# A change to a kernel

A Trainium2 kernel in raw Bass. Each change is traced through the code before it is run; then its result is given, and at the end why.

## The inputs

From the reference program:

~~~python
kernel_name = 'mk_flamingo_gated_d4_seqx_r4_e1ae16'
~~~

The reference program's inputs, by name, type and shape:

~~~text
x: float32 [8, 256, 256]
ctx_1024: float32 [8, 77, 256]
mask_BxS2_bf1: bool [8, 77]
g_xattn: float32 [4]
g_ffn: float32 [4]
L0_xattn_fm_w: float32 [16, 16]
L0_xattn_fm_b: float32 [16]
L0_xattn_fc_w: float32 [256, 512]
L0_xattn_fc_b: float32 [256]
L0_ffn_weight: float32 [256, 256]
L1_xattn_Wq: float32 [256, 256]
L1_xattn_bq: float32 [256]
L1_xattn_Wk: float32 [256, 256]
L1_xattn_bk: float32 [256]
L1_xattn_Wv: float32 [256, 256]
L1_xattn_bv: float32 [256]
L1_ffn_W1: float32 [1024, 256]
L1_ffn_b1: float32 [1024]
L1_ffn_W2: float32 [256, 1024]
L1_ffn_b2: float32 [256]
L2_xattn_wq_w: float32 [256, 256]
L2_xattn_wq_b: float32 [256]
L2_xattn_wk_w: float32 [256, 256]
L2_xattn_wk_b: float32 [256]
L2_xattn_wv_w: float32 [256, 256]
L2_xattn_wv_b: float32 [256]
L2_xattn_wo_w: float32 [256, 256]
L2_xattn_wo_b: float32 [256]
L2_ffn_router_w: float32 [8, 256]
L2_ffn_w1: float32 [8, 256, 1024]
L2_ffn_w2: float32 [8, 1024, 256]
L3_xattn_W1: float32 [256, 256]
L3_xattn_b1: float32 [256]
L3_xattn_W2: float32 [256, 256]
L3_xattn_b2: float32 [256]
L3_xattn_gamma: float32 [256]
L3_xattn_beta: float32 [256]
L3_ffn_weights: float32 [256, 256]
L3_ffn_scale: float32 [256]
L3_ffn_bias: float32 [256]
~~~

## The kernel

This version passes the check below. Parts that the changes do not touch are left out, as marked.

~~~python
B, S, D = 8, 256, 256
P = 128
CH = D // P
TT = B * S // P
TB = S // P
KEYS = 77
NK = B * KEYS
HALF = NK // 2
HEADS = 16
HG = 4
GR = HEADS // HG
GK = HG * KEYS
FF = 4 * D
E = 8
# ... lines 15 to 18 left out
PAIRS = B // 2
ITEMS = 2 * GR
# ... lines 21 to 24 left out
def build(nc, a, out, phases=8):
# ... lines 26 to 34 left out
    with ctx:
        def sb(name, shape, dt=f32):
            return ctx.enter_context(nc.sbuf_tensor(name, shape, dt))
        def sem(name):
            return ctx.enter_context(nc.semaphore(name))
# ... lines 40 to 47 left out
            def past(self, n):
                return n + (self.base + 1)
        def shared(name, per_phase):
            s, base, out = counted(name).sem, 0, {}
            for n, k in per_phase.items():
                out[n] = Share(s, base)
                base += k
            return out
        class Chain:
            def __init__(self, eng, s, base=0):
                self.eng, self.s, self.base, self.n = eng, s, base, 0
            def step(self, ins):
                self.n += 1
                ins.then_inc(self.s.sem, 1)
            def settle(self):
                self.eng.wait_ge(self.s.sem, self.s.past(self.base + self.n))
            def link(self, ins):
                self.step(ins)
                self.settle()
        class Tally:
            def __init__(self, s):
                self.sem, self.n = s, 0
            def mark(self, ins):
# ... lines 71 to 78 stand in the diff
        EW = CH * FF
        EARLY = 5
        arena_at = [EARLY * EW]
        def arena(n, parts=P):
            at = arena_at[0]
            arena_at[0] += n
            assert arena_at[0] <= 2 * E * EW
            return experts[0:parts, at:at + n]
        spare_at = [0]
        def spare(n, parts=P):
            at = spare_at[0]
            spare_at[0] += n
            assert spare_at[0] <= EARLY * EW
            return experts[0:parts, at:at + n]
        key1 = spare(CH * NK).rearrange("p (g n) -> p g n", g=CH)
        val1 = spare(B * D, KEYS)
        xna, xng = ([spare(TB * D).rearrange("p (t d) -> p t d", t=TB) for _ in range(2)] for _ in range(2))
# ... lines 96 to 113 stand in the diff
        kb = [arena(GR * GK).rearrange("p (g n) -> p g n", g=GR) for _ in range(2)]
        pr = [arena(TB * GK).rearrange("p (t n) -> p t n", t=TB) for _ in range(2)]
# ... lines 116 to 128 stand in the diff
        kb0, kb1 = (k[:, :, :].rearrange("p g n -> p (g n)") for k in kb)
        xq = [k[:, 0:S].bitcast(bf16).rearrange("p (t d) -> p t d", t=TB) for k in (kb0, kb1)]
        hq = [k[:, S:S + FF // 2].bitcast(bf16) for k in (kb0, kb1)]
        kx = [k[:, 0:GR * 2 * KEYS].rearrange("p (g n) -> p g n", g=GR) for k in (kb0, kb1)]
        stage1 = xkeep[:, 0:8, :].rearrange("p t d -> p (t d)")
        stage2 = xkeep[:, 8:16, :].rearrange("p t d -> p (t d)")
        ident = sb("ident", [P, P])
# ... lines 136 to 139 left out
        xn = [sb(f"xn{i}", [P, TB, D]) for i in range(2)]
        xnT = [sb(f"xnT{i}", [P, CH, S]) for i in range(2)]
        wk = [sb(f"wk{i}", [P, 4, S]) for i in range(2)]
        ptall = sb("ptall", [P, 2 * HG * S + 304])
# ... lines 144 to 150 stand in the diff
        st = [sb(f"st{i}", [P, TB, 6]) for i in range(2)]
        mv = [sb(f"mv{i}", [P, TB, 2]) for i in range(2)]
        rs = [sb(f"rs{i}", [P, TB]) for i in range(2)]
        st_a, mv_a, rs_a = ([sb(f"{n}_a{i}", [P, TB, w]) for i in range(2)] for n, w in (("st", 6), ("mv", 2), ("rs", 1)))
        st_b, mv_b, rs_b = ([sb(f"{n}_b{i}", [P, TB, w]) for i in range(2)] for n, w in (("st", 6), ("mv", 2), ("rs", 1)))
        st_e, mv_e, rs_e = ([sb(f"{n}_e{i}", [P, TB, w]) for i in range(2)] for n, w in (("st", 6), ("mv", 2), ("rs", 1)))
        rs_l = [sb(f"rs_l{i}", [P, TB, 1]) for i in range(2)]
        nm_l, nm_a, nm_b, nm_e = ([sb(f"nm_{n}{i}", [P, TB]) for i in range(2)] for n in "labe")
        ssum = [sb(f"ssum{i}", [P, 8]) for i in range(2)]
        mhalf = sb("mhalf", [P, TB])
        mone = sb("mone", [P, TB])
        sm = sb("sm", [P, 2, 4, 8])
        m8 = [sb(f"m8{i}", [P, 8, 8]) for i in range(2)]
# ... lines 164 to 174 left out
        def rows7(k):
            at = EARLY * EW + 2 * k * TB * D
# ... lines 177 to 179 left out
        rwT = sb("rwT", [P, CH, E])
        lg = [sb(f"lg{i}", [P, TB, E]) for i in range(2)]
        ix = [sb(f"ix{i}", [P, TB, 8], u32) for i in range(2)]
        topv = sb("topv", [P, TT, 2])
        topi = sb("topi", [P, TT, 2])
# ... lines 185 to 207 left out
        ps = [ctx.enter_context(nc.psum_tensor(f"ps{i}", [P, 2, 512], f32)) for i in range(4)]
        def bank(i):
            return ps[i // 2][:, i % 2, :]
# ... lines 211 to 213 left out
        SC = B * GR
        NORMS = (0, 4, 5)
        s_x = sem("s_x")
        s_ctx = sem("s_ctx")
        s_cst = sem("s_cst")
        s_w = {n: sem(f"s_w{n}") for n in (0, 1, 2, 3, 4, 5, 7)}
        s_we = sem("s_we")
# ... lines 221 to 240 stand in the diff
        q_p = shared("q_p", {0: B, 4: B})
        q_s = shared("q_s", {0: 2 * B, 4: 2 * B})
        xb_s = shared("xb_s", {0: B, 4: B})
        kb_s = shared("kb_s", {0: B, 4: 2 * B})
        sc_p = shared("sc_p", {0: SC, 4: SC})
        sc_r = shared("sc_r", {0: SC, 4: SC})
# ... lines 247 to 259 left out
        f_p = shared("f_p", {0: B, 4: TT})
# ... lines 261 to 264 left out
        keep_s = counted("keep_s")
        lg_p = counted("lg_p")
# ... lines 267 to 279 left out
        own_v = Tally(sem("own_v"))
        own_p = Tally(sem("own_p"))
# ... lines 282 to 309 left out
        rt_l = counted("rt_l")
        rt_m = counted("rt_m")
# ... lines 312 to 338 stand in the diff
        val2 = vall[:, 0:B * HEADS * 32].rearrange("p (b h e) -> p b h e", b=B, h=HEADS)
        pair2 = vall[:, 0:B * HEADS * 32].rearrange("p (b c s h e) -> p b c s h e", b=B, c=CH, s=2, h=HG)
        k2 = kall[:, CH:2 * CH, :]
        top_parts = {ITEMS * q + 10 + (0, 4, 5, 6)[m]: 4 * q + m for q in range(PAIRS - 1) for m in range(4)}
# ... lines 343 to 345 left out
        def _(sp):
            xv = a["x"].rearrange("b (t p) d -> p (b t) d", p=P)
            sp.dma_start(ident[:, :], a["ident"]).then_inc(s_ctx, 16)
            sp.dma_start(ctxn[:, :, :], a["ctx"].rearrange("b k d -> k b d")).then_inc(s_ctx, 16)
            for dst, key in ((lower, "lower"), (iota, "iota"), (hsel, "hsel"), (cols, "cols")):
                sp.dma_start(dst[:, :], a[key]).then_inc(s_cst, 16)
            sp.dma_start(graw[:, :], a["g"].partition_broadcast(P)).then_inc(s_cst, 16)
            sp.dma_start(rows, a["rows"].partition_broadcast(KEYS)).then_inc(s_cst, 16)
            sp.dma_start(row0[:, :], a["row0"]).then_inc(s_cst, 16)
            sp.dma_start(fmw[:, :, :], a["fmw"]).then_inc(s_w[0], 16)
            sp.dma_start(gb[:, :, :], a["outb"].partition_broadcast(P)).then_inc(s_w[0], 16)
            sp.dma_start(x[:, :, :], xv).then_inc(s_x, 16)
            sp.dma_start(fcw[:, :, :], a["fcw"].rearrange("(c p) n -> p c n", p=P)).then_inc(s_fcw, 16)
            sp.dma_start(sgw[:, :, :], a["sgw"].rearrange("(c p) n -> p c n", p=P)).then_inc(s_w[1], 16)
            for w, key in ((w1q, "w1q"), (w1k, "w1k"), (w1v, "w1v")):
                sp.dma_start(w[:, :, :], a[key].rearrange("(c p) n -> p c n", p=P)).then_inc(s_w[2], 16)
            sp.dma_start(stage1.rearrange("p (c n) -> p c n", c=CH), a["bw1"].rearrange("(c p) n -> p c n", p=P)).then_inc(s_w[3], 16)
            sp.dma_start(b1bc, a["bb1"].partition_broadcast(P)).then_inc(s_w[3], 16)
            sp.dma_start(b2bc, a["bb2"].partition_broadcast(P)).then_inc(s_w[3], 16)
            for w, key in ((w2q, "w2q"), (w2k, "w2k"), (w2v, "w2v")):
                sp.dma_start(w[:, :, :], a[key].rearrange("(c p) n -> p c n", p=P)).then_inc(s_w[4], 16)
            sp.dma_start(w2o[:, :, :], a["w2o"].rearrange("(c p) n -> p c n", p=P)).then_inc(s_w[4], 16)
            sp.dma_start(mrow8[:, :], a["mask"].partition_broadcast(P)).then_inc(s_w[4], 16)
            sp.dma_start(rwT[:, :, :], a["rw"].rearrange("(c p) n -> p c n", p=P)).then_inc(s_w[5], 16)
            sp.wait_ge(s_seeded, 1)
            if phases >= 3:
                sp.wait_ge(f_p[0].sem, f_p[0].past(B))
                sp.dma_start(stage2.rearrange("p (c n) -> p c n", c=FF // P),
                             a["bw2"].rearrange("(c p) n -> p c n", p=P)).then_inc(s_bw2, 16)
            if phases >= 6:
                def first(e):
                    sp.dma_start(experts[:, e * EW:(e + 1) * EW].rearrange("p (c n) -> p c n", c=CH),
                                 a["ew1"][e].rearrange("(c p) n -> p c n", p=P)).then_inc(s_we, 16)
                def second(e):
# ... lines 380 to 391 stand in the diff
                    sp.dma_start(xs_d[b * S:(b + 1) * S, :].rearrange("(t p) d -> p t d", p=P),
                                 xkeep[:, TB * b:TB * b + TB, :]).then_inc(s_kd, 16)
                sp.wait_ge(s_kd, B * 16)
                for w, key in ((w3a, "w3a"), (w3b, "w3b"), (w3f, "w3f")):
                    sp.dma_start(w, a[key].rearrange("(c p) n -> p c n", p=P)).then_inc(s_w[7], 16)
                sp.dma_start(bc3, a["bc3"].partition_broadcast(P)).then_inc(s_w[7], 16)
                sp.dma_start(xkeep[:, 13:14, :], a["b2"].partition_broadcast(P)).then_inc(s_w[7], 16)
                for u in range(3):
                    sp.wait_ge(s_st[u], MT // 3 * 16)
                yv = yt_d[B * S:3 * B * S, :].rearrange("(k b t p) d -> b p k t d", k=2, b=B, t=TB)
                for b in range(B):
                    if b >= 4:
                        sp.wait_ge(s_y[b % 4], 2 * 16)
                    for k in range(2):
                        sp.dma_start(got[:, b, k, :, :], yv[b][:, k, :, :]).then_inc(s_y[b % 4], 16)
            for b in range(B):
                sp.wait_ge(d8, b + 1)
                sp.dma_start(out[b].rearrange("(t p) d -> p t d", p=P), x[:, TB * b:TB * b + TB, :]).then_inc(s_out, 16)
            sp.wait_ge(s_out, 16 * B)
# ... lines 411 to 424 stand in the diff
            def post_scale(b, eps, means, scale, shift, ready, taken, out, base=0):
                p = b % 2
# ... lines 427 to 429 left out
                n = own_p.mark(nc.gpsimd.tensor_scalar(scale[p][:, :, 0], means[p][:, :, 1], eps, None, ALU.add))
                gp.wait_ge(own_p.sem, n)
                n = own_p.mark(nc.gpsimd.tensor_tensor(scale[p][:, :, 0], scale[p][:, :, 0], mhalf[:, :], ALU.pow))
                gp.wait_ge(own_p.sem, n)
# ... lines 434 to 437 left out
            def lx_scale(b):
                post_scale(b, 1e-5, mv_e, rs_e, nm_e, stat[0].sem, nrm[0].sem, rstd[0].sem, stat[0].past(0))
            def lx_keys(b):
# ... lines 441 to 446 left out
                src = kall[:, :, b * KEYS:(b + 1) * KEYS].unsqueeze(2).broadcast_to([P, GR, 2, KEYS])
# ... lines 448 to 512 left out
            if phases >= 4:
                def top_scale(q):
                    for p in range(2):
                        gp.wait_ge(stat[4].sem, stat[4].past(4 * q + 2 * p + 2))
                        if q:
                            gp.wait_ge(nrm[4].sem, nrm[4].past(2 * q - 1 + p))
                        n = own_p.mark(nc.gpsimd.tensor_scalar(rs_l[p][:, :, 0], mv[p][:, :, 1], 1e-5, None, ALU.add))
                        gp.wait_ge(own_p.sem, n)
                        n = own_p.mark(nc.gpsimd.tensor_tensor(rs_l[p][:, :, 0], rs_l[p][:, :, 0], mhalf[:, :], ALU.pow))
                        gp.wait_ge(own_p.sem, n)
                        for t in range(TB):
# ... lines 524 to 529 stand in the diff
                    b, u = 2 * (i // ITEMS) + i % 2, i % 2
                    gp.wait_ge(sc_r[4].sem, sc_r[4].past(i + 1))
# ... lines 532 to 534 left out
                def top_shift(i):
# ... lines 536 to 538 left out
                    nc.gpsimd.tensor_tensor(dv, dv, mx[u][:, :].unsqueeze(2).broadcast_to([P, TB * HG, KEYS]),
                                            ALU.subtract).then_inc(sc_d.sem, 1)
                    if i + 2 < N4:
                        top_pads(u)
                def top_keys(q, p, c):
                    if q:
                        gp.wait_ge(sc_p[4].sem, sc_p[4].past(ITEMS * q - 5 + 4 * c + p))
                    d2 = kb[p][:, 2 * c:2 * c + 2, :].rearrange("p g (h k) -> p (g h) k", h=HG)
                    at = (2 * q + p) * KEYS
                    src = k2[:, c, at:at + KEYS].unsqueeze(1).broadcast_to([P, 8, KEYS])
                    sel = hsel[:, 4:12].unsqueeze(2).broadcast_to([P, 8, KEYS])
                    nc.gpsimd.tensor_tensor(d2, src, sel, ALU.mult).then_inc(kb_s[4].sem, 1)
                def top_bias(q, p):
                    gp.wait_ge(nrm[4].sem, nrm[4].past(2 * q + p + 1))
                    two = x[:, 4 * q + 2 * p:4 * q + 2 * p + 2, :]
# ... lines 554 to 565 left out
                gp.wait_ge(done[3].sem, done[3].past(TT))
# ... lines 567 to 571 left out
                for k in range(N4 + 2):
# ... lines 573 to 576 left out
                    q, j = k // ITEMS, k % ITEMS
                    if k + 1 < N4:
                        top_mask(k + 1)
                    if k < N4 and j in (4, 5):
                        top_bias(q, j - 4)
                    if q + 1 < PAIRS:
                        if j == 0:
# ... lines 584 to 591 stand in the diff
                                        .broadcast_to([P, 2 * TT, MT]), ALU.mult).then_inc(inv_q, 1)
                gp.wait_ge(s_kd, B * 16)
                gp.wait_ge(keep_s.sem, keep_s.past(B))
# ... lines 595 to 608 left out
            def post_beta(b):
                two = x[:, TB * b:TB * b + TB, :]
                gp.wait_ge(n7, B + b + 1)
                nc.gpsimd.tensor_tensor(two, two, betg.unsqueeze(1).broadcast_to([P, TB, D]), ALU.add).then_inc(bet7, 1)
# ... lines 613 to 639 left out
        def _(ac):
            for s in seeds:
                ac.sem_inc(s, 1)
# ... lines 643 to 653 stand in the diff
                for h in range(2):
                    ac.wait_ge(s_ctp.sem, s_ctp.past(2 * c + h + 1))
                    copy(ctxT[:, c, h * HALF:(h + 1) * HALF], bank(2 * c + h)[:, 0:HALF]).then_inc(s_cta.sem, 1)
# ... lines 657 to 661 left out
            def post_norm(dst, src, scale, shift):
                for t in range(TB):
                    ins = nc.scalar.activation(dst[:, t, :], src[:, t, :], ACT.Identity, bias=shift[:, t:t + 1],
                                               scale=scale[:, t, :])
                return ins
            def lx_norm(b):
                p = b % 2
                ac.wait_ge(rstd[0].sem, rstd[0].past(b + 1))
                if b >= 2:
                    ac.wait_ge(xtp[0].sem, xtp[0].past(b - 1))
                post_norm(xna[p], rows2(b), rs_e[p], nm_e[p]).then_inc(nrm[0].sem, 1)
            def lx_turned(b):
                p = b % 2
                ac.wait_ge(xtp[0].sem, xtp[0].past(b + 1))
# ... lines 676 to 858 left out
            if phases >= 4:
                def top_norm(q, p):
                    ac.wait_ge(rstd[4].sem, rstd[4].past(2 * q + p + 1))
                    if q:
                        ac.wait_ge(xtp[4].sem, xtp[4].past(2 * q - 1 + p))
                    for t in range(TB):
# ... lines 865 to 870 stand in the diff
                        if q:
                            ac.wait_ge(q_p[4].sem, q_p[4].past(2 * q - 1 + p))
                        copy(xnT[p][:, :, :].rearrange("p c s -> p (c s)"), bank(4 + p)).then_inc(xts[4].sem, 1)
# ... lines 874 to 878 left out
                def top_scores(i):
# ... lines 880 to 883 left out
                    nc.scalar.activation(topv8[u][:, :, 0:KEYS].rearrange("p (t h) k -> p t h k", t=TB),
                                         ps[u][:, :, 0:GK].rearrange("p t (h k) -> p t h k", h=HG),
                                         ACT.Copy).then_inc(sc_r[4].sem, 1)
# ... lines 887 to 892 left out
                def top_exp(i):
# ... lines 894 to 898 left out
                    for j in range(8):
                        row = flat(pr[u])[:, j, :]
# ... lines 901 to 914 left out
                ac.wait_ge(done[3].sem, done[3].past(TT))
# ... lines 916 to 922 left out
                for k in range(N4 + 3):
# ... lines 924 to 933 left out
                    if k + 1 < N4:
                        top_scores(k + 1)
                    if 1 <= k < N4 + 1:
                        top_exp(k - 1)
                    if 2 <= k < N4 + 2:
# ... lines 939 to 953 stand in the diff
                ac.wait_ge(routed.sem, routed.past(1))
                def gelu(j):
# ... lines 956 to 958 left out
                    nc.scalar.activation(hidT[j % 2].rearrange("p (v n) -> p v n", v=2), ps[j % 2][:, :, :],
                                         ACT.Gelu).then_inc(m_g.sem, 1)
                def result(j):
# ... lines 962 to 964 left out
                    copy(ysb[j % 3], bank(4)[:, 0:D]).then_inc(m_ys.sem, 1)
# ... lines 966 to 1024 left out
            def post_probs(b):
# ... lines 1026 to 1029 left out
                copy(pt[p][:, 0:S], bank(1)[0:KEYS, S:2 * S]).then_inc(pt7, 1)
# ... lines 1031 to 1048 left out
                    post_turned(k - 2)
                if 0 <= k - 4 < B:
                    post_norm8(k - 4)
# ... lines 1052 to 1081 stand in the diff
            nc.vector.tensor_copy(identb[:, :], ident[:, :]).then_inc(s_set.sem, 1)
            neg = fmw[:, :, :].rearrange("p g (h s e) -> p (g h) s e", h=HG, s=2)[:, :, 1, :]
            nc.vector.tensor_scalar(neg, neg, -1.0, None, ALU.mult).then_inc(s_set.sem, 1)
            nc.vector.tensor_tensor(cols[:, 0:1], cols[:, 0:1], cols[:, 15:16], ALU.mult).then_inc(s_set.sem, 1)
            v0 = vall[:, 0:B * HEADS * 32].rearrange("p (b h e) -> p b h e", b=B, h=HEADS)
            def post_stats(b, src, stats, means, taken, out, base=0):
                p = b % 2
                at = [own_v.mark(nc.vector.bn_stats(stats[p][:, t, :], src[:, t, :])) for t in range(TB)]
                if b >= 2:
                    ve.wait_ge(taken, base + b - 1)
                for t in range(TB):
                    ve.wait_ge(own_v.sem, at[t])
                    ins = nc.vector.bn_aggr(means[p][:, t, :], stats[p][:, t, :])
                ins.then_inc(out, 1)
            def lx_stats(b):
                post_stats(b, rows2(b), st_e, mv_e, rstd[0].sem, stat[0].sem, stat[0].past(0))
# ... lines 1098 to 1183 left out
            def mid_values2(b):
# ... lines 1185 to 1187 left out
                for h in range(2):
                    src, row = (v.rearrange("p (c s h e) -> p c s h e", c=CH, s=2, h=HG)[:, :, h]
# ... lines 1190 to 1213 left out
            def mid_over(b):
                p = b % 2
                ve.wait_ge(ae, b + 1)
                at = 2 * TB * (b // 2 % 2)
# ... lines 1218 to 1220 left out
            def mid_sum_a(b):
# ... lines 1222 to 1224 left out
                at = 2 * TB * (b // 2 % 2) + TB
                for t in range(TB):
                    row = x[:, TB * b + t, :]
# ... lines 1228 to 1261 left out
            def mid_sum_g(b, t):
                ve.wait_ge(go, TB * b + t + 1)
                ve.wait_ge(gbi, b + 1)
                row = x[:, TB * b + t, :]
# ... lines 1266 to 1326 left out
            if phases >= 4:
# ... lines 1328 to 1341 left out
                def drop_least(i):
# ... lines 1343 to 1363 left out
                    for half in range(2):
                        ve.wait_ge(tk_r.sem, tk_r.past(base + half + 5))
# ... lines 1366 to 1377 stand in the diff
                ve.wait_ge(s_w[4], 5 * 16)
                c4 = Chain(ve, prep_v[4])
# ... lines 1380 to 1385 left out
                for k in range(N4 + 2):
                    if k < N4:
# ... lines 1388 to 1426 stand in the diff
                c5.link(nc.vector.tensor_tensor(oh3, iota[:, 0:E].unsqueeze(1).broadcast_to([P, 2 * TT, E]),
                                                topi[:, :, :].rearrange("p t k -> p (t k)").unsqueeze(2)
                                                .broadcast_to([P, 2 * TT, E]), ALU.is_equal))
                c5.link(nc.vector.tensor_tensor(gate2[:, :, 0], topv[:, :, 1], topv[:, :, 0], ALU.subtract))
                lead, own = 8 * 16, slice(8 * 16, 24 * 16)
# ... lines 1432 to 1440 left out
                for k in range(4):
                    src, dst = (sum0, sum1) if k % 2 == 0 else (sum1, sum0)
# ... lines 1443 to 1549 left out
            def post_combine(b):
                ve.wait_ge(s_y[b % 4], 2 * 16 * (b // 4 + 1))
                at = [0, 0]
                for k in range(2):
                    for t in range(TB):
                        if k:
                            ve.wait_ge(own_v.sem, at[t])
                        row = x[:, TB * b + t, :]
# ... lines 1558 to 1606 left out
            def post_gated(b):
                p = b % 2
                two = x[:, TB * b:TB * b + TB, :]
# ... lines 1610 to 1615 left out
            def post_stats8(b):
                two = x[:, TB * b:TB * b + TB, :]
                ve.wait_ge(own_v.sem, gated[b])
                post_stats(b, two, st_e, mv_e, r8, c8, B)
            def post_out(b):
                two = x[:, TB * b:TB * b + TB, :]
# ... lines 1622 to 1625 left out
                nc.vector.scalar_tensor_tensor(two, ye, gates[:, 7:8], two, ALU.mult, ALU.add).then_inc(d8, 1)
# ... lines 1627 to 1646 left out
                if 0 <= k - 5 < B:
                    post_stats8(k - 5)
# ... lines 1649 to 1663 stand in the diff
                    for b in range(4):
                        ins = nc.tensor.transpose(bank(2 * c + h)[:, b * KEYS:(b + 1) * KEYS],
                                                  ctxn[:, 4 * h + b, c * P:(c + 1) * P], ident[0:KEYS, 0:KEYS])
# ... lines 1667 to 1680 left out
            def flip(dst, src):
                for c in range(CH):
                    for t in range(TB):
                        ins = nc.tensor.transpose(dst[:, c * S + t * P:c * S + (t + 1) * P],
                                                  src[:, t, c * P:(c + 1) * P], ident[:, :])
                return ins
# ... lines 1687 to 1722 left out
            def lx_flip_p(b, j, v):
# ... lines 1724 to 1728 left out
                for h in range(2):
                    for t in range(TB):
                        at = t * 2 * KEYS + h * KEYS
# ... lines 1732 to 1974 left out
            if phases >= 4:
# ... lines 1976 to 2005 left out
                def top_probs(i):
# ... lines 2007 to 2009 left out
                    if q < PAIRS and j == 3:
                        pe.wait_ge(xts[4].sem, xts[4].past(2 * q + 2))
                    elif q < PAIRS and j in (4, 5):
                        pe.wait_ge(q_s[4].sem, q_s[4].past(4 * q + 2 * (j - 3)))
                    for h in range(HG):
                        for t in range(TB):
                            at = (h % 2) * S + t * P
# ... lines 2017 to 2019 left out
                def top_values(i):
                    q, j, u = i // ITEMS, i % ITEMS, i % 2
# ... lines 2022 to 2024 left out
                        pe.wait_ge(oc_s, (i - 2) // 4 * 2 + u + 1)
                    for h in range(HG):
# ... lines 2027 to 2032 stand in the diff
                    pe.wait_ge(sc_r[4].sem, sc_r[4].past(min(k + 2, N4)))
# ... lines 2034 to 2040 stand in the diff
                    ins.then_inc(f_p[4].sem, 1)
                top_turn(0)
# ... lines 2043 to 2049 left out
                for k in range(N4 + 4):
                    q, j = k // ITEMS, k % ITEMS
                    if k + 2 < N4:
                        top_scores(k + 2)
                    if k in top_parts:
# ... lines 2055 to 2060 stand in the diff
                            top_turn(q + 1)
                        if j in (4, 5):
                            top_queries(q + 1, j - 4)
                    if k >= N4 + 2:
# ... lines 2065 to 2086 stand in the diff
                pe.wait_ge(inv_q, 1)
                for k in range(4):
                    pe.wait_ge(inv_v.sem, inv_v.past(k + 1))
# ... lines 2090 to 2094 left out
            if phases >= 6:
                pe.wait_ge(routed.sem, routed.past(1))
                pe.wait_ge(s_we, 2 * E * 16)
# ... lines 2098 to 2104 left out
                def first(j):
                    pe.wait_ge(m_xs.sem, m_xs.past(j + 1))
                    if j >= 2:
                        pe.wait_ge(m_g.sem, m_g.past(j - 1))
                    for v in (1, 0):
                        pe.wait_ge(m_w.sem, m_w.past(2 * j + 2 - v))
                        for k in range(FF // P // 2):
                            for c in range(CH):
                                ins = nc.tensor.matmul(ps[j % 2][:, v, k * P:(k + 1) * P],
                                                       tilew[:, v, c, k * P:(k + 1) * P], xTb[j % 3][:, c, :],
                                                       start=c == 0, stop=c == CH - 1)
                        half = m_hh if v else m_h
                        ins.then_inc(half.sem, 1)
                def second(j):
                    pe.wait_ge(m_g.sem, m_g.past(j + 1))
                    pe.wait_ge(m_ys.sem, m_ys.past(j))
                    e = pe.value_load(eid[0:1, j:j + 1], min_val=0, max_val=E - 1)
                    for k in range(FF // P):
                        ins = nc.tensor.matmul(bank(4)[:, 0:D], hidT[j % 2][:, k * P:(k + 1) * P],
                                               experts[:, bass.ds(e * EW + (E * EW + k * D), D)], start=k == 0,
                                               stop=k == FF // P - 1)
                    ins.then_inc(m_y.sem, 1)
# ... lines 2127 to 2141 left out
            def post_second(b):
# ... lines 2143 to 2146 left out
                for t in range(TB):
                    dst = bank(5)[:, t * D:(t + 1) * D]
# ... lines 2149 to 2157 left out
            def post_last(b):
# ... lines 2159 to 2162 left out
                for t in range(TB):
                    dst = bank(7)[:, t * D:(t + 1) * D]
# ... lines 2165 to 2233 left out
def kernel(**inputs):
# ... lines 2235 to 2241 left out
    fmw = np.zeros((128, 2, 4, 2, 16), fm.dtype)
# ... lines 2243 to 2294 left out
~~~

## The check

Each version is built for the chip and then run in the instruction-level simulator with its race detector on. The run must end, and the outputs must be finite and agree with the reference within bounds. A version can fail by a data race, a semaphore race, a deadlock, NaN or inf, wrong values, a read of memory that it has not written, or a refusal by the build. The simulator fills memory that was never written with NaN and refuses most reads of bytes that still belong to an earlier tile. The race detector takes semaphore waits and drains, with what follows from them, as order. Queue order serves between TensorE's matmuls and transposes, except in the row-tile case below; on another engine it does not order a compute instruction's write after an earlier compute instruction's read, whatever the distance. It also counts as data races, when nothing orders them, two engines on one PSUM bank and 32-partition quadrant, reads included; two matmuls from different row tiles of one tiling mode into one bank and quadrant; and two Pool instructions in which different Q7 cores both read or both write the same 16 partitions, the cores being counted from each operand's start partition. A wait on an engine's compute instruction covers its earlier compute instructions. Most reads of SBUF or PSUM bytes last written under another tensor's name are refused, padding included.

## Change 1, to the kernel above

~~~diff
--- before.py
+++ after.py
@@ -71,8 +71,6 @@
                 ins.then_inc(self.sem, 1)
                 self.n += 1
                 return self.n
-        def apart(eng):
-            eng.sem_inc(s_apart, 1)
         x = sb("x", [P, TT, D])
         xkeep = sb("xkeep", [P, TT, D])
         experts = sb("experts", [P, 2 * E * CH * FF])
@@ -96,18 +94,20 @@
         xTa = [spare(CH * S).rearrange("p (c s) -> p c s", c=CH) for _ in range(2)]
         wq = [spare(CH * S).rearrange("p (c s) -> p c s", c=CH) for _ in range(2)]
         xqT = [spare(S).bitcast(bf16).rearrange("p (c s) -> p c s", c=CH) for _ in range(2)]
+        def halves(width):
+            return arena(CH * width).rearrange("p (c n) -> p c n", c=CH)
         fcw = arena(4 * D).rearrange("p (c n) -> p c n", c=4)
-        sgw = arena(CH * D).rearrange("p (c n) -> p c n", c=CH)
-        w1q = arena(CH * D).rearrange("p (c n) -> p c n", c=CH)
-        w1k = arena(CH * D).rearrange("p (c n) -> p c n", c=CH)
-        w1v = arena(CH * D).rearrange("p (c n) -> p c n", c=CH)
-        w2q = arena(CH * D).rearrange("p (c n) -> p c n", c=CH)
-        w2k = arena(CH * D).rearrange("p (c n) -> p c n", c=CH)
-        w2v = arena(CH * D).rearrange("p (c n) -> p c n", c=CH)
-        w2o = arena(CH * D).rearrange("p (c n) -> p c n", c=CH)
-        gb = arena(2 * D).rearrange("p (c n) -> p c n", c=2)
+        sgw, w1q, w1k, w1v = (halves(D) for _ in range(4))
         tern1 = arena(EW // 2).bitcast(bf16).rearrange("p (c n) -> p c n", c=CH)
         tern2 = arena(EW // 2).bitcast(bf16).rearrange("p (c n) -> p c n", c=FF // P)
+        b1bc = arena(FF)
+        b2bc = arena(D)
+        w2k, w2v = halves(D), halves(D)
+        rows = arena(2 * D, KEYS).rearrange("p (k n) -> p k n", k=2)
+        fmw = arena(2 * P).rearrange("p (g n) -> p g n", g=2)
+        assert arena_at[0] == (E + 1) * EW
+        w2q, w2o = halves(D), halves(D)
+        gb = arena(2 * D).rearrange("p (c n) -> p c n", c=2)
         kall = arena(GR * NK).rearrange("p (g n) -> p g n", g=GR)
         vall = arena(B * HEADS * 33, KEYS)
         kb_at = arena_at[0]
@@ -116,13 +116,9 @@
         top = [arena(TB * HG * PADDED) for _ in range(2)]
         dd = [v[:, 0:TB * GK].rearrange("p (t n) -> p t n", t=TB) for v in top]
         topv8 = [v.rearrange("p (j k) -> p j k", k=PADDED) for v in top]
-        fmw = arena(2 * P).rearrange("p (g n) -> p g n", g=2)
-        b1bc = arena(FF)
-        b2bc = arena(D)
         soft = [pr[0], dd[0], pr[1], dd[1]]
         pa = [v[:, 0:TB * KEYS].rearrange("p (t k) -> p t k", t=TB) for v in top]
         hT = [v.rearrange("p t n -> p (t n)")[:, 0:FF // 2].bitcast(bf16) for v in pr]
-        osb = [arena(TB * P).rearrange("p (t n) -> p t n", t=TB) for _ in range(2)]
         ktmp = kall[:, :, :].rearrange("p g n -> p (g n)")
         vtmp = experts[:, kb_at:kb_at + EW]
         hmag = [xkeep[:, 4 * u:4 * u + 4, :].rearrange("p t d -> p (t d)") for u in range(2)]
@@ -144,7 +140,6 @@
         pt = [ptall[0:KEYS, i * HG * S:(i + 1) * HG * S] for i in range(2)]
         oT = [xkeep[:, 8 + 4 * i:12 + 4 * i, :] for i in range(2)]
         row0 = sb("row0", [P, P])
-        rows = arena(2 * D, KEYS).rearrange("p (k n) -> p k n", k=2)
         cols = sb("cols", [P, 20])
         gates = sb("gates", [P, 2 * 4])
         graw = sb("graw", [P, 2 * 4])
@@ -221,20 +216,18 @@
         s_fcw = sem("s_fcw")
         s_out = sem("s_out")
         s_seeded = sem("s_seeded")
-        s_apart = sem("s_apart")
         s_set = counted("s_set")
         s_setp = counted("s_setp")
         s_ctp = counted("s_ctp")
         s_cta = counted("s_cta")
         s_gate = counted("s_gate")
-        stat = shared("stat", {0: B, 4: TT, 5: TT})
+        stat = shared("stat", {0: B, 4: TT, 5: B})
         rstd = shared("rstd", {n: B for n in NORMS})
         nrm = shared("nrm", {n: B for n in NORMS})
         xtp = shared("xtp", {n: B for n in NORMS})
         xts = shared("xts", {n: B for n in NORMS})
         done = shared("done", {0: B, 3: TT, 4: TT})
-        pool = shared("pool", {5: B})
-        dve = shared("dve", {n: TT for n in NORMS if n})
+        dve = shared("dve", {4: TT})
         prep_p = {n: counted(f"prep_p{n}") for n in (0,)}
         prep_a = {n: counted(f"prep_a{n}") for n in (0, 4)}
         prep_v = {n: counted(f"prep_v{n}") for n in (0, 1, 3, 4)}
@@ -312,27 +305,9 @@
         rt_i = counted("rt_i")
         rt_c = counted("rt_c")
         block = ctx.enter_context(nc.Block())
-        def least(n):
-            return max(n, 0) if isinstance(n, int) else n
         TERN = 16
         def rows2(b):
             return x[:, TB * b:TB * b + TB, :]
-        def ahead_steps(eng, step):
-            step(-1, False, True)
-            with eng.Fori(0, PAIRS - 1) as q:
-                step(q, True, True)
-            step(PAIRS - 1, True, False)
-        def head_steps(eng, step):
-            lag = 4
-            for s in range(lag):
-                step(0, s, True)
-            for bb in range(PAIRS - 1):
-                for s in range(lag, ITEMS + lag):
-                    step(bb, s, True)
-            for s in range(lag, ITEMS + lag):
-                step(PAIRS - 1, s, False)
-        def live(i, ahead):
-            return 0 <= i and (ahead or i < ITEMS)
         def late(n):
             return E * EW + n * EW
         N4 = SC
@@ -380,12 +355,11 @@
                     sp.dma_start(experts[:, late(e):late(e) + EW].rearrange("p (c n) -> p c n", c=FF // P),
                                  a["ew2"][e].rearrange("(c p) n -> p c n", p=P)).then_inc(s_we, 16)
                 sp.wait_ge(done[3].sem, done[3].past(TT))
-                for e in range(EARLY):
+                for e in range(E):
                     first(e)
+                second(0)
                 sp.wait_ge(done[4].sem, done[4].past(TT))
-                for e in range(EARLY, E):
-                    first(e)
-                for e in range(E):
+                for e in range(1, E):
                     second(e)
                 for b in range(B):
                     sp.wait_ge(keep_s.sem, keep_s.past(b + 1))
@@ -411,14 +385,6 @@
         @block.gpsimd
         def _(gp):
             gp.wait_ge(s_seeded, 1)
-            def ln_rstd(n, bb, eps):
-                for p in range(2):
-                    gp.wait_ge(stat[n].sem, stat[n].past(4 * bb + 2 * p + 2))
-                    gp.wait_ge(nrm[n].sem, nrm[n].past(2 * bb))
-                    apart(gp)
-                    nc.gpsimd.tensor_scalar(rs[p][:, :], mv[p][:, :, 1], eps, None, ALU.add).then_inc(pool[n].sem, 1)
-                    gp.wait_ge(pool[n].sem, pool[n].past(2 * bb + p + 1))
-                    nc.gpsimd.tensor_tensor(rs[p][:, :], rs[p][:, :], mhalf[:, :], ALU.pow).then_inc(rstd[n].sem, 1)
             nc.gpsimd.memset(ones[:, :], 1.0).then_inc(s_setp.sem, 1)
             nc.gpsimd.memset(mhalf[:, :], -0.5).then_inc(s_setp.sem, 1)
             nc.gpsimd.memset(mone[:, :], -1.0).then_inc(s_setp.sem, 1)
@@ -524,6 +490,19 @@
                             ins = nc.gpsimd.tensor_scalar(nm_l[p][:, t:t + 1], mv[p][:, t, 0:1], rs_l[p][:, t, :], -1.0,
                                                           ALU.mult, ALU.mult)
                         ins.then_inc(rstd[4].sem, 1)
+                def l5_scale(b):
+                    p = b % 2
+                    gp.wait_ge(stat[5].sem, stat[5].past(b + 1))
+                    if b >= 2:
+                        gp.wait_ge(keep_s.sem, keep_s.past(b - 1))
+                    n = own_p.mark(nc.gpsimd.tensor_scalar(rs_b[p][:, :, 0], mv_b[p][:, :, 1], 1e-5, None, ALU.add))
+                    gp.wait_ge(own_p.sem, n)
+                    n = own_p.mark(nc.gpsimd.tensor_tensor(rs_b[p][:, :, 0], rs_b[p][:, :, 0], mhalf[:, :], ALU.pow))
+                    gp.wait_ge(own_p.sem, n)
+                    for t in range(TB):
+                        ins = nc.gpsimd.tensor_scalar(nm_b[p][:, t:t + 1], mv_b[p][:, t, 0:1], rs_b[p][:, t, :], -1.0,
+                                                      ALU.mult, ALU.mult)
+                    ins.then_inc(rstd[5].sem, 1)
                 def top_pads(u):
                     return nc.gpsimd.memset(topv8[u][:, :, KEYS:PADDED], BIG)
                 def top_mask(i):
@@ -584,8 +563,11 @@
                             top_scale(q + 1)
                         if j in (2, 3, 6, 7):
                             top_keys(q + 1, j % 2, j // 4)
+                    if k == N4:
+                        l5_scale(0)
             if phases >= 5:
-                ahead_steps(gp, lambda q, own, ahead: ln_rstd(5, q + 1, 1e-5) if ahead else None)
+                for b in range(1, B):
+                    l5_scale(b)
             if phases >= 6:
                 gp.wait_ge(inv_h, 1)
                 nc.gpsimd.tensor_tensor(spots[:, :, 1, :], here, iota[:, P + 2 * TT:P + 4 * TT].unsqueeze(2)
@@ -643,11 +625,6 @@
             ac.sem_inc(s_seeded, 1)
             def copy(dst, src):
                 return nc.scalar.activation(dst, src, ACT.Copy)
-            def turned(n, bb, used, per):
-                for p in range(2):
-                    ac.wait_ge(xtp[n].sem, xtp[n].past(2 * bb + p + 1))
-                    ac.wait_ge(used.sem, used.past(per * bb))
-                    copy(xnT[p][:, :, :].rearrange("p c s -> p (c s)"), bank(p)).then_inc(xts[n].sem, 1)
             ac.wait_ge(s_cst, 7 * 16)
             nc.scalar.activation(gates[:, :], graw[:, :], ACT.Tanh).then_inc(s_gate.sem, 1)
             for c in range(CH):
@@ -865,6 +842,17 @@
                         ins = nc.scalar.activation(xn[p][:, t, :], x[:, 4 * q + 2 * p + t, :], ACT.Identity,
                                                    bias=nm_l[p][:, t:t + 1], scale=rs_l[p][:, t, :])
                     ins.then_inc(nrm[4].sem, 1)
+                def l5_norm(b):
+                    p = b % 2
+                    ac.wait_ge(rstd[5].sem, rstd[5].past(b + 1))
+                    if b >= B // 2:
+                        ac.wait_ge(f_p[4].sem, f_p[4].past(TT))
+                    post_norm(xkeep[:, TB * b:TB * b + TB, :], rows2(b), rs_b[p], nm_b[p]).then_inc(keep_s.sem, 1)
+                def l5_turned(b):
+                    ac.wait_ge(xtp[5].sem, xtp[5].past(b + 1))
+                    if b >= 2:
+                        ac.wait_ge(lg_p.sem, lg_p.past(b - 1))
+                    copy(xnT[b % 2][:, :, :].rearrange("p c s -> p (c s)"), bank(2)).then_inc(xts[5].sem, 1)
                 def top_turned(q):
                     for p in range(2):
                         ac.wait_ge(xtp[4].sem, xtp[4].past(2 * q + p + 1))
@@ -939,15 +927,13 @@
                         top_turned_probs(k - 2)
                     if k // ITEMS + 1 < PAIRS and k % ITEMS in (1, 2):
                         top_norm(k // ITEMS + 1, k % ITEMS - 1)
+                    if k == N4:
+                        l5_norm(0)
             if phases >= 5:
-                ac.wait_ge(done[4].sem, done[4].past(TT))
-                def step5(q, own, ahead):
-                    if ahead:
-                        for p in range(2):
-                            ac.wait_ge(nrm[5].sem, nrm[5].past(2 * q + 2 + p + 1))
-                            copy(xkeep[:, bass.ds(4 * q + 4 + 2 * p, 2), :], xn[p][:, :, :]).then_inc(keep_s.sem, 1)
-                        turned(5, q + 1, lg_p, 2)
-                ahead_steps(ac, step5)
+                for b in range(1, B):
+                    l5_norm(b)
+                    l5_turned(b - 1)
+                l5_turned(B - 1)
                 ac.wait_ge(rt_v.sem, rt_v.past(2))
                 nc.scalar.activation(gate2[:, :, 1], gate2[:, :, 0], ACT.Exp).then_inc(rt_a.sem, 1)
             if phases >= 6:
@@ -1052,30 +1038,6 @@
         @block.vector
         def _(ve):
             ve.wait_ge(s_seeded, 1)
-            def ln_stats(n, bb):
-                for p in range(2):
-                    for t in range(TB):
-                        nc.vector.bn_stats(st[p][:, t, :], x[:, 4 * bb + 2 * p + t, :]).then_inc(dve[n].sem, 1)
-                for p in range(2):
-                    for t in range(TB):
-                        ve.wait_ge(dve[n].sem, dve[n].past(4 * bb + 2 * p + t + 1))
-                        ve.wait_ge(rstd[n].sem, rstd[n].past(2 * bb))
-                        apart(ve)
-                        nc.vector.bn_aggr(mv[p][:, t, :], st[p][:, t, :]).then_inc(stat[n].sem, 1)
-            def ln_rows(n, bb, used):
-                for p in range(2):
-                    ve.wait_ge(rstd[n].sem, rstd[n].past(2 * bb + p + 1))
-                    ve.wait_ge(used.sem, used.past(2 * bb))
-                    for t in range(TB):
-                        ins = nc.vector.tensor_scalar(xn[p][:, t, :], x[:, 4 * bb + 2 * p + t, :], mv[p][:, t, 0:1],
-                                                      rs[p][:, t:t + 1], ALU.subtract, ALU.mult)
-                    ins.then_inc(nrm[n].sem, 1)
-            def ln(n, bb, used):
-                ln_stats(n, bb)
-                ln_rows(n, bb, used)
-            def residual(n, bb, p, t, src, factor):
-                row = x[:, 4 * bb + 2 * p + t, :]
-                nc.vector.scalar_tensor_tensor(row, src, factor, row, ALU.mult, ALU.add).then_inc(done[n].sem, 1)
             ve.wait_ge(s_cst, 7 * 16)
             ve.wait_ge(s_w[0], 2 * 16)
             ve.wait_ge(s_ctx, 2 * 16)
@@ -1366,12 +1328,45 @@
                         for j in range(4 * half, 4 * half + 4):
                             ins = nc.vector.match_replace(d[j], m8b[u][:, j, :], d[j], -BIG)
                     ins.then_inc(tk_s.sem, 1)
+                def top_last(p):
+                    ve.wait_ge(f_p[4].sem, f_p[4].past(4 * (PAIRS - 1) + 2 * p + 2))
+                    ve.wait_ge(xb_s[4].sem, xb_s[4].past(2 * (PAIRS - 1) + p + 1))
+                    two = x[:, 4 * (PAIRS - 1) + 2 * p:4 * (PAIRS - 1) + 2 * p + 2, :]
+                    nc.vector.scalar_tensor_tensor(two, bank(p).rearrange("p (t d) -> p t d", t=TB), gates[:, 2:3], two,
+                                                   ALU.mult, ALU.add).then_inc(done[4].sem, 2)
+                def l5_stats(b):
+                    p = b % 2
+                    ve.wait_ge(done[4].sem, done[4].past(TB * b + TB))
+                    at = [own_v.mark(nc.vector.bn_stats(st_b[p][:, t, :], x[:, TB * b + t, :])) for t in range(TB)]
+                    if b >= 2:
+                        ve.wait_ge(rstd[5].sem, rstd[5].past(b - 1))
+                    for t in range(TB):
+                        ve.wait_ge(own_v.sem, at[t])
+                        ins = nc.vector.bn_aggr(mv_b[p][:, t, :], st_b[p][:, t, :])
+                    ins.then_inc(stat[5].sem, 1)
+                def l5_take(b):
+                    ve.wait_ge(lg_p.sem, lg_p.past(b + 1))
+                    nc.vector.tensor_copy(lg[b % 2][:, :, :], bank(3)[:, 0:TB * E].rearrange("p (t e) -> p t e", t=TB)
+                                          ).then_inc(rt_l.sem, 1)
+                def l5_choose(b):
+                    p = b % 2
+                    ve.wait_ge(rt_l.sem, rt_l.past(b + 1))
+                    for t in range(TB):
+                        ins = nc.vector.max(m8[p][:, t, :], lg[p][:, t, :])
+                    ins.then_inc(rt_m.sem, 1)
+                    ve.wait_ge(rt_m.sem, rt_m.past(b + 1))
+                    for t in range(TB):
+                        ins = nc.vector.max_index(ix[p][:, t, :], m8[p][:, t, :], lg[p][:, t, :])
+                    ins.then_inc(rt_i.sem, 1)
+                def l5_keep(b):
+                    p = b % 2
+                    ve.wait_ge(rt_i.sem, rt_i.past(b + 1))
+                    nc.vector.tensor_copy(topv[:, TB * b:TB * b + TB, :], m8[p][:, 0:2, 0:2]).then_inc(rt_c.sem, 1)
+                    nc.vector.tensor_copy(topi[:, TB * b:TB * b + TB, :], ix[p][:, :, 0:2]).then_inc(rt_c.sem, 1)
                 def top_residual(q, m, k):
                     ve.wait_ge(f_p[4].sem, f_p[4].past(4 * q + m + 1))
                     ve.wait_ge(xb_s[4].sem, xb_s[4].past(2 * q + m // 2 + 1))
-                    src = bank(m)[:, 0:D].rearrange("p (h n) -> p h n", h=CH)
-                    if q < PAIRS - 1:
-                        src = ps[(k + 1) % 2][:, :, 512 - P:512]
+                    src = ps[(k + 1) % 2][:, :, 512 - P:512]
                     row = x[:, 4 * q + m, :].rearrange("p (h n) -> p h n", h=CH)
                     nc.vector.scalar_tensor_tensor(row, src, gates[:, 2:3], row, ALU.mult, ALU.add).then_inc(done[4].sem, 1)
                 top_stats(0)
@@ -1388,39 +1383,26 @@
                         drop_least(k)
                     else:
                         top_sums(k - 2)
+                    if k == N4:
+                        for b in range(2):
+                            l5_stats(b)
                     if k % ITEMS == ITEMS - 1 and k // ITEMS + 2 < PAIRS:
                         top_stats(k // ITEMS + 2)
                     if k in top_parts:
                         top_residual(top_parts[k] // 4, top_parts[k] % 4, k)
-                for m in range(4):
-                    top_residual(PAIRS - 1, m, N4)
+                for b in range(2, 5):
+                    l5_stats(b)
+                for p in range(2):
+                    top_last(p)
             if phases >= 5:
-                ve.wait_ge(done[4].sem, done[4].past(TT))
-                def step5(q, own, ahead):
-                    if ahead:
-                        ve.wait_ge(keep_s.sem, keep_s.past(2 * q + 2))
-                        ln(5, q + 1, xtp[5])
-                    if not own:
-                        return
-                    for p in range(2):
-                        ve.wait_ge(lg_p.sem, lg_p.past(2 * q + p + 1))
-                        nc.vector.tensor_copy(lg[p][:, :, :], bank(2 + p)[:, 0:TB * E].rearrange(
-                            "p (t e) -> p t e", t=TB)).then_inc(rt_l.sem, 1)
-                    for p in range(2):
-                        ve.wait_ge(rt_l.sem, rt_l.past(2 * q + p + 1))
-                        apart(ve)
-                        for t in range(TB):
-                            nc.vector.max(m8[p][:, t, :], lg[p][:, t, :]).then_inc(rt_m.sem, 1)
-                    for p in range(2):
-                        for t in range(TB):
-                            ve.wait_ge(rt_m.sem, rt_m.past(4 * q + 2 * p + t + 1))
-                            apart(ve)
-                            nc.vector.max_index(ix[p][:, t, :], m8[p][:, t, :], lg[p][:, t, :]).then_inc(rt_i.sem, 1)
-                    for p in range(2):
-                        ve.wait_ge(rt_i.sem, rt_i.past(4 * q + 2 * p + 2))
-                        nc.vector.tensor_copy(topv[:, bass.ds(4 * q + 2 * p, 2), :], m8[p][:, 0:2, 0:2]).then_inc(rt_c.sem, 1)
-                        nc.vector.tensor_copy(topi[:, bass.ds(4 * q + 2 * p, 2), :], ix[p][:, :, 0:2]).then_inc(rt_c.sem, 1)
-                ahead_steps(ve, step5)
+                for b in range(B):
+                    if b + 5 < B:
+                        l5_stats(b + 5)
+                    l5_take(b)
+                    if b:
+                        l5_keep(b - 1)
+                    l5_choose(b)
+                l5_keep(B - 1)
                 ve.wait_ge(rt_c.sem, rt_c.past(16))
                 c5 = Chain(ve, rt_v)
                 oh3 = oh.rearrange("p (q e) -> p q e", e=E)
@@ -1649,15 +1631,6 @@
         @block.tensor
         def _(pe):
             pe.wait_ge(s_seeded, 1)
-            def turn(n, bb):
-                for p in range(2):
-                    pe.wait_ge(nrm[n].sem, nrm[n].past(2 * bb + p + 1))
-                    pe.wait_ge(xts[n].sem, xts[n].past(2 * bb))
-                    for c in range(CH):
-                        for t in range(TB):
-                            ins = nc.tensor.transpose(bank(p)[:, c * S + t * P:c * S + (t + 1) * P],
-                                                      xn[p][:, t, c * P:(c + 1) * P], ident[:, :])
-                    ins.then_inc(xtp[n].sem, 1)
             pe.wait_ge(s_ctx, 2 * 16)
             for c in range(CH):
                 for h in range(2):
@@ -2027,6 +2000,23 @@
                         ins = nc.tensor.matmul(bank(6 + u)[32 * h:32 * h + 32, 0:S], val2[:, 2 * q + u, j // 2 * HG + h, :],
                                                pt[u][:, h * S:(h + 1) * S], start=s2 == 0, stop=s2 == 1)
                     ins.then_inc(pv_p[4].sem, 1)
+                def l5_flip(b):
+                    pe.wait_ge(keep_s.sem, keep_s.past(b + 1))
+                    if b == 0:
+                        pe.wait_ge(sc_r[4].sem, sc_r[4].past(N4))
+                        pe.wait_ge(done[4].sem, done[4].past(4 * (PAIRS - 1)))
+                    else:
+                        pe.wait_ge(xts[5].sem, xts[5].past(b))
+                    flip(bank(2), xkeep[:, TB * b:TB * b + TB, :]).then_inc(xtp[5].sem, 1)
+                def l5_logits(b):
+                    pe.wait_ge(xts[5].sem, xts[5].past(b + 1))
+                    if b:
+                        pe.wait_ge(rt_l.sem, rt_l.past(b))
+                    for t in range(TB):
+                        for c in range(CH):
+                            ins = nc.tensor.matmul(bank(3)[:, t * E:(t + 1) * E], xnT[b % 2][:, c, t * P:(t + 1) * P],
+                                                   rwT[:, c, :], start=c == 0, stop=c == CH - 1)
+                    ins.then_inc(lg_p.sem, 1)
                 def top_final(q, m, k):
                     p, t = m // 2, m % 2
                     pe.wait_ge(oc_s, ITEMS // 2 * q + p + 3)
@@ -2034,7 +2024,9 @@
                     if q == PAIRS - 1:
                         pe.wait_ge(done[4].sem, done[4].past(4 * q))
                     for h in range(CH):
-                        dst = bank(m)[:, h * P:(h + 1) * P] if q == PAIRS - 1 else ps[(k + 1) % 2][:, h, 512 - P:512]
+                        dst = ps[(k + 1) % 2][:, h, 512 - P:512]
+                        if q == PAIRS - 1:
+                            dst = bank(p)[:, t * D + h * P:t * D + (h + 1) * P]
                         for g in range(CH):
                             ins = nc.tensor.matmul(dst, oT[p][:, CH * (q % 2) + g, t * P:(t + 1) * P],
                                                    w2o[:, g, h * P:(h + 1) * P], start=g == 0, stop=g == CH - 1)
@@ -2055,6 +2047,8 @@
                         top_final(top_parts[k] // 4, top_parts[k] % 4, k)
                     if 2 <= k < N4 + 2:
                         top_probs(k - 2)
+                        if k == N4 + 1:
+                            l5_flip(0)
                         top_values(k - 2)
                     if q + 1 < PAIRS:
                         if j == 3:
@@ -2065,22 +2059,11 @@
                         for m in range(2 * (k - N4 - 2), 2 * (k - N4 - 1)):
                             top_final(PAIRS - 1, m, k)
             if phases >= 5:
-                pe.wait_ge(done[4].sem, done[4].past(TT))
                 pe.wait_ge(s_w[5], 16)
-                def step5(q, own, ahead):
-                    if own:
-                        for p in range(2):
-                            pe.wait_ge(xts[5].sem, xts[5].past(2 * q + p + 1))
-                            pe.wait_ge(rt_l.sem, rt_l.past(2 * q))
-                            for t in range(TB):
-                                for c in range(CH):
-                                    ins = nc.tensor.matmul(bank(2 + p)[:, t * E:(t + 1) * E],
-                                                           xnT[p][:, c, t * P:(t + 1) * P], rwT[:, c, :], start=c == 0,
-                                                           stop=c == CH - 1)
-                            ins.then_inc(lg_p.sem, 1)
-                    if ahead:
-                        turn(5, q + 1)
-                ahead_steps(pe, step5)
+                for b in range(1, B):
+                    l5_flip(b)
+                    l5_logits(b - 1)
+                l5_logits(B - 1)
                 pe.wait_ge(rt_v.sem, rt_v.past(1))
                 nc.tensor.matmul(bank(1)[:, 0:256], ones[:, :], oh, start=True, stop=True).then_inc(rt_p.sem, 1)
                 nc.tensor.matmul(bank(0)[:, 0:256], lower[:, :], oh, start=True, stop=True).then_inc(rt_p.sem, 1)
~~~

### Trace

1. The diff in order.
- `apart` and `s_apart` go.
- The arena is re-ordered. `b1bc`, `b2bc`, `rows` and `fmw` move forward, `w2q`, `w2o` and `gb` move back, and `osb` goes.
- `stat[5]` shrinks to B, `dve` keeps only 4, and `pool` and the loop helpers go.
- SP now loads `first(0..7)` and `second(0)` after `done[3]`, and the other `second(e)` after `done[4]`.
- GpSimd gains `l5_scale`.
- ACT gains `l5_norm` (into `xkeep`) and `l5_turned` (bank 2 to `xnT`).
- VectorE gains `top_last`, `l5_stats`, `l5_take`, `l5_choose` and `l5_keep`.
- PE gains `l5_flip` (bank 2) and `l5_logits` (bank 3). `top_final` for the last pair now writes banks 0 and 1.

2. Arena sums in elements, with EW = 2048 and start 10240.
- `fcw` ends at 11264, four halves at 13312, `tern1` at 14336, `tern2` at 15360, `b1bc` at 16384.
- `b2bc` ends at 16640, `w2k` and `w2v` at 17664, `rows` at 18176, `fmw` at 18432. That equals (E+1)*EW, so the assert holds.
- The total drops by the 512 of `osb`, so the limit assert holds as before.
- `vtmp` (2048) still lies inside `kb` (2464).

3. Early expert loads. `first(5..7)` writes 10240..16384 and `second(0)` writes 16384..18432, both behind `sp.wait_ge(done[3].sem, done[3].past(TT))`. Could phase 4 still read `w2k`, `w2v`, `rows` or `fmw`? `mid_values2` builds `val2` in the middle phase, and `top_keys` reads `k2` in `kall` (at 19968 and up), not `w2k`. Arena names that phase 4 visibly needs, such as `w2o` and `kall`, lie past 18432, and `second(1)` waits for `done[4]`. The projection lines for `k2` are left out. Nothing printed reads the overwritten part after `done[3]`.

4. Count of `done[4]`. `top_parts` gives 12 single increments, at k = 10, 14, 15, 16 up to 26, 30, 31, 32. `top_last` adds 2 twice, giving 16 = TT. All come from VectorE, so no wait can be met by a different engine's increment.

5. Banks of the last pair. `dst = bank(p)[:, t * D + h * P:...]` uses bank 0 for m = 0, 1 (k = 34) and bank 1 for m = 2, 3 (k = 35). Could VectorE read a bank PE is still writing? `top_last(0)` waits for `f_p` 14, when bank 0 is finished, and `top_last(1)` for 16. Each `start`/`stop` group closes before the next one opens in the same bank. By the Trainium skill's page on PSUM, `first_mm` clears only bits, so finished columns keep their data. Earlier readers of `ps[0]` are covered by the `sc_r` wait and by `done[4]` at 12.

6. Bank 2 at `l5_flip(0)`, PE k = 33. Earlier users of `ps[1]` are scores 31, read by ACT, and the residual at k = 32, which reads `ps[33 % 2]`. The waits are `sc_r` at 32 and `done[4]` at 12, and that twelfth increment is exactly this residual. Both close. Bank 3's first logits follow the same waits in PE order. Later flips wait for `xts[5].past(b)`, ACT's read of bank 2. Later logits wait for `rt_l.past(b)`, VectorE's read of bank 3.

7. Deadlock around k = 32. VectorE does `l5_stats(0)` and `l5_stats(1)`, which need `done[4]` 2 and 4, already met, before `top_residual(2, 3)`. GpSimd's `l5_scale(0)` then needs `stat[5]` 1. ACT's `l5_norm(0)` needs `rstd[5]` 1. PE's flip at k = 33 needs `keep_s` 1 and `done[4]` 12, and the latter needs PE's k = 32 `top_final`, already issued. PE issues `top_probs(31)` before the flip, so ACT k = 33 is fed. No cycle appears in the printed lines.

8. Later trips.
- `l5_stats(4)` needs `rstd[5]` 3, so `l5_scale(2)`, so `keep_s` 1 from ACT k = 32.
- `l5_stats(5)` needs `rstd` 4, so `l5_scale(3)`, so `keep_s` 2 from `l5_norm(1)`.
- `l5_stats(6)` needs `done[4]` 14 and `rstd` 5, so `keep_s` 3 from `l5_norm(2)`. That stands behind `l5_turned(0)`, which needs only flip 0.
- `l5_stats(7)` needs `rstd` 6, so `keep_s` 4 from `l5_norm(3)`. That stands behind `l5_turned(1)`, which needs flip 1, which needs `keep_s` 2 and `xts` 1. All earlier.
- `l5_norm(4)` needs `f_p` TT, and PE issues the final matmuls before `l5_flip(1)`.
- `l5_turned(7)` needs `lg_p` 6, whose logits need `rt_l` 5. That runs out cleanly.

9. VectorE reuse of buffers. Does `bn_stats` for b = 2 overwrite `st_b[0]` while `bn_aggr` of b = 0 reads it? The Trainium skill's VectorE page says the pipeline flush is no data fence, so a wait is needed. The wait on `own_v` for b = 1's `bn_stats` covers the earlier `bn_aggr`. `mv_b` is held by `rstd[5].past(b - 1)`, whose last GpSimd instruction comes after all reads of it.

10. Routing buffers. `lg[p]` rewritten by `l5_take(b)`: `l5_keep(b - 2)` ran in the previous trip and waited for `rt_i`, covering `max_index`. `m8[p]` and `ix[p]` rewritten by `l5_choose(b)`: the copies of `l5_keep(b - 2)` precede the `max` of b-1, and `rt_m.past(b)` was waited for. `rt_c` totals 16, matching `rt_c.past(16)`. First use of `m8` after top-k: the `own_v` waits cover `drop_least(31)`.

11. ACT and GpSimd data. `rs_b` and `nm_b` are rewritten after `keep_s.past(b - 1)`, counted at ACT's last read. GpSimd chains its own results through `own_p`. `xnT[0]` is first rewritten after `xtp[5]` 1, a PE instruction that follows all `top_queries`. Later writes wait for `lg_p.past(b - 1)`. `xkeep` rows 0..7 do not meet `oT` (rows 8..15), and b ≥ 4 waits for `f_p` TT. Shapes [P,2,1], [P,2,2] and [P,2] match their uses.

12. Removed names. `stat[5]` gets 8 increments after `stat[4]`, with base 24. No printed line still uses `osb`, `apart`, `pool`, `live`, `least` or `ln`.

13. Forecast. The riskiest new access is the `l5_flip(0)` write of bank 2, closed by `pe.wait_ge(done[4].sem, done[4].past(4 * (PAIRS - 1)))` with the `sc_r` wait. The residual doubt is the early overwrite of `w2k`/`w2v`/`fmw`, whose readers are partly left out. The printed lines point to a pass.

Verdict before the run: it passes the check (chance of passing: 80 in 100).

### Result

The version failed with a data race.

~~~text
RaceCondition: Single-core race (core 0)
WRITE(xkeep) without proper synchronization with prior op READ(xkeep) which is PE instruction #1912, but this WRITE is only synchronized with PE instructions through #1906. The current op is SDMA packets on HWDGE queue of SP (qSPDynamicHW) engines 0,1,2,3,4,5,6,7,8,9,10,11,12,13,14,15 (#55 on engine 0).
Prior Instruction I-11893 :  PE Matmult out=[dt.float32@ps1_set+128:[[1024, 128], [1, 128]]] in=[dt.float32@ident_set:[[128, 128], [1, 128]], dt.float32@xkeep_set+3328:[[4096, 128], [1, 128]]] start_tensor_calc=True stop_tensor_calc=True is_transpose=True tile_size=(128, 128) tile_position=(0, 0) 
Current Instruction I-120 :  SP DMACopy out=[dt.float32@xkeep_set+3328:[[4096, 128], [1, 256]]] in=[dt.float32@in_b2_set:[[0, 128], [1, 256]]] queue=qSPDynamicHW mode=Copy oob_is_err=True cce_op=AluOpType.bypass single_packet=False ant_dge_precooked=True  update:S[s_w7]+=16
~~~

## Trying a fix

The write is SP's `b2` load into `xkeep[:, 13:14, :]` (13 * 256 = 3328). The read is the c = 0, t = 1 transpose of `l5_flip(6)`. SP waits only for `keep_s` 8 and its own `s_kd`. ACT issues `l5_norm(7)` after `l5_turned(5)`, which waited for `xtp[5]` 6: `l5_flip(5)`, PE #1906. The four matmuls of `l5_logits(4)` are #1907 to #1910, so the read is #1912. The change set this off with `flip(bank(2), xkeep[:, TB * b:TB * b + TB, :])`; PE formerly read `xn`. SP must see `xtp[5]` reach B. Placed after the `s_kd` wait, it also guards the other loads, should any likely lie in `xkeep`. GpSimd's later work follows `inv_h`, likely behind the routing of all logits.

~~~diff
--- before.py
+++ after.py
@@ -367,4 +367,5 @@
                                  xkeep[:, TB * b:TB * b + TB, :]).then_inc(s_kd, 16)
                 sp.wait_ge(s_kd, B * 16)
+                sp.wait_ge(xtp[5].sem, xtp[5].past(B))
                 for w, key in ((w3a, "w3a"), (w3b, "w3b"), (w3f, "w3f")):
                     sp.dma_start(w, a[key].rearrange("(c p) n -> p c n", p=P)).then_inc(s_w[7], 16)
~~~

Each `l5_flip` increments `xtp[5]` once, on its last transpose, so the count B covers every PE read of `xkeep` in this phase. No cycle appears: flip 7 needs `keep_s` 8 and `xts[5]` 7, which rest on ACT, VectorE, GpSimd, earlier PE work and loads SP issued earlier, not on `s_w[7]`. The remaining risk is a second fault in the left-out expert phase, where a buffer may have relied on the removed waits. Chance of passing: 85 in 100.

The patched version passed the check.

The pass confirms that the flips' reads of `xkeep` needed ordering before SP's reload. The patch cures that fault. It gives up any overlap of phase 7's weight loads with the last flips; the definitions of `w3a`, `w3b`, `w3f` and `bc3` are left out, so whether those loads also lie in `xkeep` is not shown, and the remark about `inv_h` rests on left-out lines too. The b2 load writes only row 13, which `l5_flip(6)` reads, so a count of 7 would already order that load. "SP waits only for `keep_s` 8 and its own `s_kd`" is too narrow: it also waits for `done[4]`, for one. The patched version was not run on a chip.

## Why change 1 failed

A reload of a buffer has to be ordered after every read of the bytes that it overwrites; the producer's count proves that the rows were written, and of another engine's reads only those that follow from the producer's own waits. The check's rule takes semaphore waits, with what follows from them, as order, and here they stopped short of the last flips. Before the change the old `turn` read `xn[p]`, and ACT copied those rows into `xkeep`, so these transposes did not touch the reloaded buffer.

A chip is exposed too: the Trainium skill's architecture overview says engines synchronise only through semaphores, so b2 bytes could enter the router's transposed rows (not run).

The trace in hindsight. Step 11 stopped short. It tested `xkeep` only as ACT's destination: "`xkeep` rows 0..7 do not meet `oT` (rows 8..15)", plus the `f_p` wait for b ≥ 4. It did not check the buffer's next writer, although `l5_flip` had added PE as a reader. Step 3 covered SP's early expert loads but not the unchanged SP lines after `s_kd`, where the patched version adds its wait.

Step 13 therefore named the wrong access as riskiest: the bank 2 write that it chose is closed, as step 6 found. Its "The printed lines point to a pass" was false: the b2 load, its waits and the flip's read are all printed.

To carry over. When a change makes an engine read a buffer that it did not read before, find every later writer of those bytes, unchanged DMA reloads included, and check that its waits, with what follows from them, order it after the new reader's completion and not only after the producer's.
